# A change to a kernel

A Trainium2 kernel in raw Bass. Each change is traced through the code before it is run; then its result is given, and at the end why.

## The inputs

From the reference program:

~~~python
kernel_name = 'mk_decoder_postln_d1_seqx_r8_eb86b8'
~~~

The reference program's inputs, by name, type and shape:

~~~text
x: float32 [8, 128, 512]
ctx_4096: float32 [8, 128, 512]
mask_1x1xSxS2_ff0: float32 [1, 1, 128, 128]
L0_attn_w_in: float32 [1284, 512]
L0_attn_conv_w: float32 [768, 4]
L0_attn_conv_b: float32 [768]
L0_attn_A_log: float32 [4]
L0_attn_D: float32 [4]
L0_attn_dt_bias: float32 [4]
L0_attn_w_out: float32 [512, 512]
L0_attn_ln1_w: float32 [512]
L0_attn_ln2_w: float32 [512]
L0_attn_gate_w: float32 [1792, 512]
L0_attn_up_w: float32 [1792, 512]
L0_attn_down_w: float32 [512, 1792]
L0_xattn_Wq: float32 [4096, 512]
L0_xattn_Wk: float32 [1024, 512]
L0_xattn_Wv: float32 [1024, 512]
L0_xattn_Wo: float32 [512, 4096]
L0_xattn_q_norm_w: float32 [128]
L0_xattn_k_norm_w: float32 [128]
L0_ffn_router_w: float32 [4, 512]
L0_ffn_A: float32 [4, 16, 512]
L0_ffn_B: float32 [4, 512, 16]
~~~

## The kernel

This version passes the check below. Parts that the changes do not touch are left out, as marked.

~~~python
from contextlib import ExitStack
import concourse.bass as bass
from concourse import mybir
B, L, DM = 8, 128, 512
P = 128
KT = DM // P
HALF = 4
NTOK = HALF * L
NH, DSTATE, DCONV = 4, 128, 4
NCONV = 6
NPIECE = NCONV + NH
INTER = 1792
MLP_IT = INTER // (2 * P)
GROUPS, GH, HD = 8, 4, 128
NE, RANK = 4, 16
EPS = 1e-5
LORA_SCALE = 4.0
ATANH_TERMS = 8
def build_program(nc, x, ctx_t, mask, consts, chan, rows, w_dt, w_in, w_out, w_gu, w_dn,
                  w_q, w_kv, w_o, w_ra, w_b, out):
    fp32 = mybir.dt.float32
    f32r = mybir.dt.float32r
    bf16 = mybir.dt.bfloat16
    ALU = mybir.AluOpType
    ACT = mybir.ActivationFunctionType
    X = mybir.AxisListType.X
    ctx = ExitStack()
    with ctx:
        def sb(where, name, shape, dt=fp32):
            return where.enter_context(nc.sbuf_tensor(name, shape, dt))
        def sem(name):
            return ctx.enter_context(nc.semaphore(name))
        def f32(ap):
            return ap.bitcast(fp32)
# ... lines 35 to 37 left out
        w_hi = sb(ctx, "w_hi", [P, 5120], f32r)
        w_lo = sb(ctx, "w_lo", [P, 5120], f32r)
# ... lines 40 to 53 left out
        with ExitStack() as m:
# ... lines 55 to 58 left out
            cw = sb(m, "cw", [P, NCONV * DCONV + NCONV])
            a2 = sb(m, "a2", [P, NH])
            d2 = sb(m, "d2", [P, NH])
            dt_sb = sb(m, "dt_sb", [P, B * NH])
            sp = sb(m, "sp", [P, 7, HALF * NH])
            pre = sb(m, "pre", [P, 2, HALF, L + DCONV - 1])
            cbuf = sb(m, "cbuf", [P, 3, NTOK])
            th = sb(m, "th", [P, 3, NTOK])
            xbc = sb(m, "xbc", [P, 2, NCONV, NTOK])
            dt_row = sb(m, "dt_row", [NH, NTOK])
            diag_d = sb(m, "diag_d", [P, NH, L])
            zt = sb(m, "zt", [P, NH, B * L])
            xtok = sb(m, "xtok", [P, 2, P])
# ... lines 72 to 119 left out
        bank = [ctx.enter_context(nc.psum_tensor(f"bank{i}", [P, 512], fp32)) for i in range(8)]
# ... lines 121 to 146 left out
        setup_v, setup_a, setup_p = sem("setup_v"), sem("setup_a"), sem("setup_p")
        in_mm, conv_ev, conv_c, conv_th, conv_out = (sem("in_mm"), sem("conv_ev"), sem("conv_c"),
                                                     sem("conv_th"), sem("conv_out"))
        z_th, z_out = sem("z_th"), sem("z_out")
        dt_mm, dt_ev, dt_t = sem("dt_mm"), sem("dt_ev"), sem("dt_t")
        dt_a, dt_exp_done, dt_done, diag_done = sem("dt_a"), sem("dt_exp_done"), sem("dt_done"), sem("diag_done")
# ... lines 153 to 158 left out
        vch = sem("vch")
# ... lines 160 to 175 left out
        OUT_COL = 0
        DN_COL, GU_COL = 2048, 3072
        WKV_COL = 0
        WQ_COL = [1024, 1536, 3072, 3584]
        OUT_BANK = [6, 6, 6, 6, 6, 7, 6, 7]
        WQ_SLOT = [1, 3, 4, 5]
        WO_COL = [2048, 2560, 4096, 4608]
        RAC = NE + NE * RANK
        def kv_bank(g, n, j):
            return bank[2 + j % 2] if isinstance(g, int) and g == n == 0 else bank[2]
        def mamba_raw(p):
            return raw_b[:, (p - 4) * 512:(p - 3) * 512] if 4 <= p < 8 else raw_a[:, p % 8 * 512:(p % 8 + 1) * 512]
        @block.sync
        def _(sp_eng):
            def load_x(b):
                sp_eng.dma_start(res[:, b, :], x[b]).then_inc(ld_x[b], 16)
# ... lines 192 to 278 left out
        def _(pe):
            mm = nc.tensor.matmul
            def mm3(o, l_hi, l_lo, r_hi, r_lo, first, last):
                mm(o, l_hi, r_hi, start=first, stop=False)
                mm(o, l_hi, r_lo, start=False, stop=False)
                return mm(o, l_lo, r_hi, start=False, stop=last)
            def norm_t(i, banks):
                pe.wait_ge(n_x, i + 1)
                if i >= 2:
                    pe.wait_ge(n_lo, i - 1)
                for k in range(KT):
                    t = nc.tensor.transpose(banks[i % 2][:, k * P:(k + 1) * P],
                                            xn[:, i % 2, k * P:(k + 1) * P], ident)
                t.then_inc(n_t, 1)
            order = [(n, p) for n in range(2) for p in range(NPIECE)]
            def in_step(f):
                n, p = order[f]
                pe.wait_ge(win_l, p + 1)
                pe.wait_ge(n_lo, 4 * n + 4)
                if f >= 2:
                    pn, pp = order[f - 2]
                    if pp < NCONV:
                        pe.wait_ge(conv_ev, NCONV * pn + pp + 1)
                    else:
                        pe.wait_ge(z_out, NH * pn + pp - NCONV + 1)
                for k in range(KT):
                    c0 = p * 512 + k * P
                    tok = slice(n * NTOK, (n + 1) * NTOK)
                    t = mm3(bank[f % 2][:, :], w_hi[:, c0:c0 + P], w_lo[:, c0:c0 + P],
                            act_hi[:, k, tok], act_lo[:, k, tok], k == 0, k == KT - 1)
                t.then_inc(in_mm, 1)
            def dt_step(n):
                pe.wait_ge(dt_w, 2)
                pe.wait_ge(n_lo, 4 * n + 4)
                if n:
                    pe.wait_ge(dt_a, 1)
                for k in range(KT):
                    t = mm3(bank[6][0:NH, :], wdt_hi[:, k * NH:(k + 1) * NH], wdt_lo[:, k * NH:(k + 1) * NH],
                            act_hi[:, k, n * NTOK:(n + 1) * NTOK], act_lo[:, k, n * NTOK:(n + 1) * NTOK],
                            k == 0, k == KT - 1)
                t.then_inc(dt_mm, 1)
            def dt_turn(n):
                pe.wait_ge(dt_ev, n + 1)
                for j in range(HALF):
                    t = nc.tensor.transpose(bank[6][:, j * NH:(j + 1) * NH], dt_row[:, j * L:(j + 1) * L],
                                            ident[0:NH, 0:NH])
                t.then_inc(dt_t, 1)
            def ssm1(b):
                n, tok = b // HALF, slice(b % HALF * L, (b % HALF + 1) * L)
                pe.wait_ge(conv_out, NCONV * n + NCONV)
                if b:
                    pe.wait_ge(xt_ev, b)
                nc.tensor.transpose(bank[7][:, 0:P], xbc[:, n, 0, tok], ident).then_inc(xt_mm, 1)
                pe.wait_ge(md_done, b + 1)
                if b:
                    pe.wait_ge(exp_done, b)
                mm(bank[2][:, :], strict, md[:, b % 2, :, :], start=True, stop=True).then_inc(cum_mm, 1)
                if b >= 2:
                    pe.wait_ge(att_done, b - 1)
                mm(bank[3 + b % 2][:, :], xbc[:, n, 1, tok], xbc[:, n, 2:6, tok], start=True, stop=True).then_inc(sc_mm, 1)
            def ssm2(b):
                pe.wait_ge(att_done, b + 1)
                pe.wait_ge(xt_ev, b + 1)
                if b:
                    pe.wait_ge(y1_done, b)
                mm(bank[5][:, :], xtok[:, b % 2, :], att[:, :, :], start=True, stop=True).then_inc(y_mm, 1)
            def out_step(b):
                pe.wait_ge(wout_l, 4)
                pe.wait_ge(ylo_done, b + 1)
                if b == 5:
                    pe.wait_ge(xt_ev, 8)
                elif b:
                    pe.wait_ge(o_add, b if b < 6 else b - 1)
                for k in range(NH):
                    c0 = OUT_COL + k * 512
                    t = mm3(bank[OUT_BANK[b]][:, :], y_hi[:, b % 4, k, :], y_lo[:, b % 4, k, :],
                            w_hi[:, c0:c0 + 512], w_lo[:, c0:c0 + 512], k == 0, k == NH - 1)
                t.then_inc(o_mm, 1)
# ... lines 357 to 359 left out
            tb = (bank[0], bank[1])
            in_step(0)
            dt_step(0)
            in_step(1)
            dt_turn(0)
            for f in range(2, 6):
                in_step(f)
            for i in range(4, 8):
                norm_t(i, (bank[2], bank[3]))
                in_step(i + 2)
            dt_step(1)
            in_step(10)
            dt_turn(1)
            ssm1(0)
            in_step(11)
            ssm1(1)
            in_step(12)
            ssm2(0)
            ssm1(2)
            in_step(13)
            ssm2(1)
            ssm1(3)
            in_step(14)
            ssm2(2)
            in_step(15)
            ssm2(3)
            in_step(16)
            in_step(17)
            ssm1(4)
            in_step(18)
            ssm1(5)
            in_step(19)
            ssm2(4)
            pe.wait_ge(dt_a, 2)
            out_step(0)
            ssm1(6)
            ssm2(5)
            out_step(1)
            ssm1(7)
            ssm2(6)
            out_step(2)
            ssm2(7)
            out_step(3)
            pe.wait_ge(z_out, 8)
            for i in range(8, 12):
                norm_t(i, tb)
                out_step(i - 4)
            norm_t(12, tb)
            pe.wait_ge(y1_done, 8)
            def gu_step(c, k, n, turn=None):
                m_i = 2 * n + k
                pe.wait_ge(gu_l, 4 * c + 2 * k + 2)
# ... lines 412 to 659 left out
        def _(act):
            A = nc.scalar.activation
            def square(i):
                if i < 8:
                    act.wait_ge(ld_x[i], 16)
                else:
                    act.wait_ge(o_add, i - 7)
                if i >= 1:
                    act.wait_ge(n_ssq, i)
                A(junk[:, :], res[:, i % 8, :], ACT.Square, accum_out=stat[:, i:i + 1]).then_inc(n_ssq, 1)
            def norm_hi(i, banks):
                act.wait_ge(n_t, i + 1)
                b = i % 8
                A(act_hi[:, :, b * L:(b + 1) * L], banks[i % 2][:, :].rearrange("p (k n) -> p k n", k=KT),
                  ACT.Copy).then_inc(n_hi, 1)
            def win_hi(p):
                act.wait_ge(ld_win[p % 8], 16 * (p // 8 + 1))
                A(w_hi[:, p * 512:(p + 1) * 512], mamba_raw(p), ACT.Copy).then_inc(win_h, 1)
# ... lines 678 to 693 left out
            def in_evac(f):
                n, p = order[f]
                act.wait_ge(in_mm, f + 1)
                if p < NCONV:
                    q = NCONV * n + p
                    if q == 0:
                        act.wait_ge(setup_v, 4)
                    if q >= 2:
                        act.wait_ge(conv_c, q - 1)
                    A(pre[:, q % 2, :, DCONV - 1:], bank[f % 2][:, :].rearrange("p (s n) -> p s n", s=HALF),
                      ACT.Copy)
                    if q >= 3:
                        act.wait_ge(conv_out, q - 2)
                    A(cbuf[:, q % 3, :], bank[f % 2][:, :], ACT.Identity,
                      bias=cw[:, NCONV * DCONV + p:NCONV * DCONV + p + 1],
                      scale=cw[:, p * DCONV + DCONV - 1:p * DCONV + DCONV]).then_inc(conv_ev, 1)
                else:
                    i = NH * n + p - NCONV
                    if i >= 1:
                        act.wait_ge(z_out, i)
                    A(th[:, 0, :], bank[f % 2][:, :], ACT.Tanh, scale=0.5).then_inc(z_th, 1)
            def conv_tanh(q):
                act.wait_ge(conv_c, q + 1)
                if q >= 2:
                    act.wait_ge(conv_out, q - 1)
                A(th[:, 1 + q % 2, :], cbuf[:, q % 3, :], ACT.Tanh).then_inc(conv_th, 1)
            def dt_evac(n):
                act.wait_ge(dt_mm, n + 1)
                if n:
                    act.wait_ge(dt_t, n)
                A(dt_row[:, :], bank[6][0:NH, :], ACT.Copy).then_inc(dt_ev, 1)
            def dt_exp(n):
                act.wait_ge(dt_a, n + 1)
                A(sp[:, 2, :], sp[:, 1, :], ACT.Exp).then_inc(dt_exp_done, 1)
            def x_evac(b):
                act.wait_ge(xt_mm, b + 1)
                if b >= 2:
                    act.wait_ge(y_mm, b - 1)
                A(xtok[:, b % 2, :], bank[7][:, 0:P], ACT.Copy).then_inc(xt_ev, 1)
            def decay(b):
                act.wait_ge(cum_mm, b + 1)
                if b == 0:
                    act.wait_ge(setup_v, 4)
                if b >= 2:
                    act.wait_ge(att_done, b - 1)
                for h in range(NH):
                    t = A(em[:, b % 2, h, :], bank[2][:, h * L:(h + 1) * L], ACT.Exp, scale=a2[:, h:h + 1])
                t.then_inc(exp_done, 1)
            def y_split(b):
                act.wait_ge(y1_done, b + 1)
                if b >= 4:
                    act.wait_ge(o_mm, b - 3)
                A(y_hi[:, b % 4, :, :], yb[:, b % 2, :, :], ACT.Copy).then_inc(yhi_done, 1)
            in_evac(0)
            win_hi(4)
            dt_evac(0)
            in_evac(1)
            conv_tanh(0)
            win_hi(5)
            square(4)
            in_evac(2)
            conv_tanh(1)
            win_hi(6)
            dt_exp(0)
            square(5)
            in_evac(3)
            conv_tanh(2)
            win_hi(7)
            square(6)
            in_evac(4)
            conv_tanh(3)
            win_hi(8)
            square(7)
            in_evac(5)
            conv_tanh(4)
            norm_hi(4, nb)
            win_hi(9)
            in_evac(6)
            conv_tanh(5)
            norm_hi(5, nb)
            in_evac(7)
            norm_hi(6, nb)
            in_evac(8)
            norm_hi(7, nb)
            in_evac(9)
            dt_evac(1)
            in_evac(10)
            x_evac(0)
            decay(0)
            conv_tanh(6)
            in_evac(11)
            x_evac(1)
            decay(1)
            dt_exp(1)
            conv_tanh(7)
            in_evac(12)
            x_evac(2)
            decay(2)
            conv_tanh(8)
            y_split(0)
            in_evac(13)
            x_evac(3)
            decay(3)
            conv_tanh(9)
            y_split(1)
            in_evac(14)
            conv_tanh(10)
            y_split(2)
            in_evac(15)
            def wout_hi(k):
                if k == 0:
                    act.wait_ge(ld_wout, 16)
                    act.wait_ge(in_mm, 14)
                A(w_hi[:, OUT_COL + k * 512:OUT_COL + (k + 1) * 512], raw_b[:, k * 512:(k + 1) * 512],
                  ACT.Copy).then_inc(wout_h, 1)
            wout_hi(0)
            wout_hi(1)
            conv_tanh(11)
            y_split(3)
            in_evac(16)
            wout_hi(2)
            wout_hi(3)
            in_evac(17)
            x_evac(4)
            decay(4)
            in_evac(18)
            x_evac(5)
            decay(5)
            in_evac(19)
            tb = (bank[0], bank[1])
            def gu_hi(c, i):
                act.wait_ge(ld_gu, 16 * c + 16)
                if isinstance(c, int) and c == 0:
                    act.wait_ge(in_mm, 20)
                else:
                    act.wait_ge(gu_mm, 4 * c)
                A(w_hi[:, GU_COL + i * 512:GU_COL + (i + 1) * 512], raw_a[:, i * 512:(i + 1) * 512],
                  ACT.Copy).then_inc(gu_h, 1)
            def dn_hi(c, i):
                act.wait_ge(ld_dn, 16 * c + 16)
                if not (isinstance(c, int) and c == 0):
                    act.wait_ge(o_mm, 8 + 8 * c)
                A(w_hi[:, DN_COL + i * 512:DN_COL + (i + 1) * 512], raw_b[:, i * 512:(i + 1) * 512],
                  ACT.Copy).then_inc(dn_h, 1)
            gu_hi(0, 0)
            y_split(4)
            square(8)
            x_evac(6)
            decay(6)
            gu_hi(0, 1)
            y_split(5)
            x_evac(7)
            decay(7)
            square(9)
            gu_hi(0, 2)
            y_split(6)
            square(10)
            y_split(7)
            gu_hi(0, 3)
            for i in range(8, 12):
                square(i + 3)
                norm_hi(i, tb)
            square(15)
            norm_hi(12, tb)
            def silu(c, m_i):
                act.wait_ge(gu_mm, 4 * c + m_i + 1)
                if not (isinstance(c, int) and 4 * c + m_i < 2):
                    act.wait_ge(h_done, 4 * c + m_i - 1)
                A(sg[:, m_i % 2, :], bank[(2, 4)[m_i % 2]][:, :], ACT.Silu).then_inc(silu_done, 1)
# ... lines 863 to 1077 left out
        def _(pool):
            TT = nc.gpsimd.tensor_tensor
            def lo(dst, src, hi, done):
                TT(dst, src, f32(hi), ALU.subtract).then_inc(done, 1)
            def rsqrt(i):
                pool.wait_ge(n_var, i + 1)
                TT(rstd[:, i:i + 1], var[:, i:i + 1], pow_m[:, 0:1], ALU.pow).then_inc(n_rstd, 1)
            def win_rest(p):
                pool.wait_ge(win_h, p + 1)
                s = slice(p * 512, (p + 1) * 512)
                lo(w_lo[:, s], mamba_raw(p), w_hi[:, s], win_l)
            pool.wait_ge(setup_v, 2)
            nq = NCONV * DCONV + NCONV
            for i in range(4):
                rsqrt(i)
                if i == 3:
                    win_rest(0)
            win_rest(1)
            pool.wait_ge(setup_v, 4)
            pool.wait_ge(ld_small[0], 16)
            TT(diag_d[:, :, :], d2[:, :].unsqueeze(2).to_broadcast([P, NH, L]),
               ident.unsqueeze(1).to_broadcast([P, NH, L]), ALU.mult).then_inc(diag_done, 1)
            TT(qk_w[:, :], chan_sb[:, nq:nq + 1], chan_sb[:, nq + 1:nq + 2], ALU.mult).then_inc(setup_p, 1)
            for p in range(2, 6):
                win_rest(p)
            def decay_in(b):
                pool.wait_ge(dt_done, b // HALF + 1)
                if b == 0:
                    pool.wait_ge(ld_small[6], 16)
                if b >= 2:
                    pool.wait_ge(em_done, b - 1)
                    pool.wait_ge(cum_mm, b - 1)
                TT(md[:, b % 2, :, :], dt_sb[:, b * NH:(b + 1) * NH].unsqueeze(2).to_broadcast([P, NH, L]),
                   tri_half.unsqueeze(1).to_broadcast([P, NH, L]), ALU.mult).then_inc(md_done, 1)
            def decay_out(b):
                pool.wait_ge(exp_done, b + 1)
                TT(em[:, b % 2, :, :], em[:, b % 2, :, :], md[:, b % 2, :, :], ALU.mult).then_inc(em_done, 1)
            def y_rest(b):
                pool.wait_ge(yhi_done, b + 1)
                lo(y_lo[:, b % 4, :, :], yb[:, b % 2, :, :], y_hi[:, b % 4, :, :], ylo_done)
            for i in range(4, 8):
                rsqrt(i)
                win_rest(i + 2)
            decay_in(0)
            decay_in(1)
            def wout_rest(k):
                pool.wait_ge(wout_h, k + 1)
                s = slice(OUT_COL + k * 512, OUT_COL + (k + 1) * 512)
                lo(w_lo[:, s], raw_b[:, k * 512:(k + 1) * 512], w_hi[:, s], wout_l)
# ... lines 1127 to 1129 left out
            decay_in(3)
            decay_out(2)
            y_rest(0)
            decay_out(3)
            y_rest(1)
            decay_in(4)
            y_rest(2)
            wout_rest(0)
            wout_rest(1)
            decay_in(5)
            y_rest(3)
            wout_rest(2)
            wout_rest(3)
            def gu_rest(c, i):
                pool.wait_ge(gu_h, 4 * c + i + 1)
                s = slice(GU_COL + i * 512, GU_COL + (i + 1) * 512)
                lo(w_lo[:, s], raw_a[:, i * 512:(i + 1) * 512], w_hi[:, s], gu_l)
# ... lines 1147 to 1149 left out
                lo(w_lo[:, s], raw_b[:, i * 512:(i + 1) * 512], w_hi[:, s], dn_l)
            decay_out(4)
            decay_in(6)
            decay_out(5)
            decay_in(7)
            gu_rest(0, 0)
            y_rest(4)
            decay_out(6)
            rsqrt(8)
            y_rest(5)
            decay_out(7)
            gu_rest(0, 1)
            rsqrt(9)
            gu_rest(0, 2)
            y_rest(6)
            rsqrt(10)
            y_rest(7)
            gu_rest(0, 3)
            for i in range(11, 16):
                rsqrt(i)
            def add_x(b):
                pool.wait_ge(ld_xre[b // HALF], 16)
                pool.wait_ge(n_x, 9 + b)
                TT(res[:, b, :], res[:, b, :], xre[:, b, :], ALU.add).then_inc(x_add, 1)
# ... lines 1174 to 1272 left out
        def _(dve):
            V = nc.vector
            TT, STT, TS = V.tensor_tensor, V.scalar_tensor_tensor, V.tensor_scalar
            count = [0]
            def link(ins):
                count[0] += 1
                ins.then_inc(vch, 1)
                dve.wait_ge(vch, count[0])
            def lo(dst, src, hi, done):
                TT(dst, src, f32(hi), ALU.subtract).then_inc(done, 1)
            def rms_var(i):
                dve.wait_ge(n_ssq, i + 1)
                TS(var[:, i:i + 1], stat[:, i:i + 1], 1.0 / DM, EPS, ALU.mult, ALU.add).then_inc(n_var, 1)
            def rms_x(i):
                dve.wait_ge(n_rstd, i + 1)
                if i == 0:
                    dve.wait_ge(ld_small[1], 16)
                if i >= 2:
                    dve.wait_ge(n_t, i - 1)
                STT(xn[:, i % 2, :], res[:, i % 8, :], rstd[:, i:i + 1],
                    row_sb[:, i // 8 * DM:(i // 8 + 1) * DM], ALU.mult, ALU.mult).then_inc(n_x, 1)
            def norm_lo(i, banks):
                dve.wait_ge(n_hi, i + 1)
                b = i % 8
                lo(act_lo[:, :, b * L:(b + 1) * L], banks[i % 2][:, :].rearrange("p (k n) -> p k n", k=KT),
                   act_hi[:, :, b * L:(b + 1) * L], n_lo)
            nb = (bank[2], bank[3])
            V.memset(pre[:, :, :, :], 0.0).then_inc(setup_v, 1)
            V.memset(pow_m[:, :], -0.5).then_inc(setup_v, 1)
            rms_var(0)
            rms_var(1)
# ... lines 1304 to 1319 left out
            dve.wait_ge(setup_a, 1)
            TS(a2[:, :], a2[:, :], -2.0, None, ALU.mult)
            V.tensor_copy(sp[:, 6, 0:NH], row_sb[:, 2 * DM + 2 * NH:2 * DM + 3 * NH]).then_inc(setup_v, 1)
            def conv(q, beside=None):
                p = q % NCONV
                dve.wait_ge(conv_ev, q + 1)
                c = cbuf[:, q % 3, :].rearrange("p (s n) -> p s n", s=HALF)
                for k in (2, 1, 0):
                    t = STT(c, pre[:, q % 2, :, k:k + L], cw[:, p * DCONV + k:p * DCONV + k + 1], c,
                            ALU.mult, ALU.add)
                    if k == 0:
                        t.then_inc(conv_c, 1)
                    elif k == 1 and beside:
                        count[0] += 1
                        t.then_inc(vch, 1)
                        last_tap = count[0]
                        beside[0](beside[1])
                        dve.wait_ge(vch, last_tap)
                    else:
                        link(t)
            def conv_silu(q):
                dve.wait_ge(conv_th, q + 1)
                STT(xbc[:, q // NCONV, q % NCONV, :], th[:, 1 + q % 2, :], 1.0, cbuf[:, q % 3, :],
                    ALU.add, ALU.mult).then_inc(conv_out, 1)
            def z_silu(i):
                n, h = i // NH, i % NH
                f = NPIECE * n + NCONV + h
                dve.wait_ge(z_th, i + 1)
                STT(zt[:, h, n * NTOK:(n + 1) * NTOK], th[:, 0, :], 1.0, bank[f % 2][:, :], ALU.add, ALU.mult)\
                    .then_inc(z_out, 1)
            def dt_in(n):
                dve.wait_ge(dt_t, n + 1)
                bias = sp[:, 6, 0:NH].unsqueeze(1).to_broadcast([P, HALF, NH])
                link(TT(sp[:, 0, :].rearrange("p (b h) -> p b h", h=NH),
                        bank[6][:, 0:HALF * NH].rearrange("p (b h) -> p b h", h=NH), bias, ALU.add))
                link(TS(sp[:, 1, :], sp[:, 0, :], 0.0, None, ALU.min))
                link(TS(sp[:, 0, :], sp[:, 0, :], 0.0, None, ALU.max))
                link(TT(sp[:, 3, :], sp[:, 1, :], sp[:, 0, :], ALU.subtract))
                V.tensor_copy(sp[:, 1, :], sp[:, 3, :]).then_inc(dt_a, 1)
            def dt_out(n):
                dve.wait_ge(dt_exp_done, n + 1)
                link(TS(sp[:, 3, :], sp[:, 2, :], 2.0, None, ALU.add))
                link(V.reciprocal(sp[:, 4, :], sp[:, 3, :]))
                link(TT(sp[:, 3, :], sp[:, 2, :], sp[:, 4, :], ALU.mult))
                link(TT(sp[:, 4, :], sp[:, 3, :], sp[:, 3, :], ALU.mult))
                link(TS(sp[:, 5, :], sp[:, 4, :], 2.0 / (2 * ATANH_TERMS + 1), None, ALU.mult))
                for k in range(ATANH_TERMS - 1, 0, -1):
                    link(STT(sp[:, 5, :], sp[:, 5, :], 2.0 / (2 * k + 1), sp[:, 4, :], ALU.add, ALU.mult))
                link(STT(sp[:, 5, :], sp[:, 5, :], 2.0, sp[:, 3, :], ALU.add, ALU.mult))
                TT(dt_sb[:, n * HALF * NH:(n + 1) * HALF * NH], sp[:, 5, :], sp[:, 0, :], ALU.add)\
                    .then_inc(dt_done, 1)
            def att_mul(b):
                dve.wait_ge(em_done, b + 1)
                dve.wait_ge(sc_mm, b + 1)
                if b:
                    dve.wait_ge(y_mm, b)
                else:
                    dve.wait_ge(diag_done, 1)
                link(TT(att[:, :, :], em[:, b % 2, :, :], bank[3 + b % 2][:, :].rearrange("p (h n) -> p h n", h=NH),
                        ALU.mult))
                TT(att[:, :, :], att[:, :, :], diag_d[:, :, :], ALU.add).then_inc(att_done, 1)
            def y_out(b):
                dve.wait_ge(y_mm, b + 1)
                if b >= 2:
                    dve.wait_ge(ylo_done, b - 1)
                dve.wait_ge(z_out, NH * (b // HALF) + NH)
                TT(yb[:, b % 2, :, :], zt[:, :, b * L:(b + 1) * L],
                   bank[5][:, :].rearrange("p (h n) -> p h n", h=NH), ALU.mult).then_inc(y1_done, 1)
            def add_res(i, b, o):
                dve.wait_ge(o_mm, i + 1)
                TT(res[:, b, :], res[:, b, :], bank[o][:, :], ALU.add).then_inc(o_add, 1)
            tb = (bank[0], bank[1])
            conv(0)
            conv(1)
            conv_silu(0)
            dt_in(0)
            conv(2)
            conv_silu(1)
            rms_var(4)
            conv(3)
            conv_silu(2)
            rms_x(4)
            rms_var(5)
            conv(4)
            conv_silu(3)
            rms_x(5)
            rms_var(6)
            conv(5)
            norm_lo(4, nb)
            conv_silu(4)
            rms_x(6)
            rms_var(7)
            z_silu(0)
            conv_silu(5)
            norm_lo(5, nb)
            rms_x(7)
            z_silu(1)
            norm_lo(6, nb)
            z_silu(2)
            norm_lo(7, nb)
            z_silu(3)
            dt_out(0)
            conv(6)
            dt_in(1)
            conv_silu(6)
            att_mul(0)
            conv(7)
            att_mul(1)
            conv_silu(7)
            conv(8, (y_out, 0))
            att_mul(2)
            y_out(1)
            conv_silu(8)
            conv(9)
            att_mul(3)
            y_out(2)
            conv_silu(9)
            conv(10, (y_out, 3))
            dt_out(1)
            conv_silu(10)
            conv(11)
            conv_silu(11)
            z_silu(4)
            z_silu(5)
            att_mul(4)
            z_silu(6)
            z_silu(7)
            att_mul(5)
            y_out(4)
            add_res(0, 0, OUT_BANK[0])
            rms_var(8)
            y_out(5)
            att_mul(6)
            add_res(1, 1, OUT_BANK[1])
            rms_x(8)
            rms_var(9)
            y_out(6)
            att_mul(7)
            add_res(2, 2, OUT_BANK[2])
            rms_x(9)
            rms_var(10)
            y_out(7)
            add_res(3, 3, OUT_BANK[3])
            rms_x(10)
            rms_var(11)
            norm_lo(8, tb)
            add_res(4, 4, OUT_BANK[4])
            rms_x(11)
            rms_var(12)
            norm_lo(9, tb)
            add_res(5, 5, OUT_BANK[5])
            rms_var(13)
            norm_lo(10, tb)
            rms_x(12)
            add_res(6, 6, OUT_BANK[6])
            rms_var(14)
            norm_lo(11, tb)
            rms_x(13)
            add_res(7, 7, OUT_BANK[7])
            rms_var(15)
# ... lines 1480 to 1735 left out
_OUT = ((B, L, DM), "float32")
def kernel(x, ctx_4096, mask_1x1xSxS2_ff0, L0_attn_w_in, L0_attn_conv_w, L0_attn_conv_b, L0_attn_A_log,
# ... lines 1738 to 1748 left out
    cut = [0, 512, 1280, 1284]
# ... lines 1750 to 1782 left out
    args = {k: nc.dram_tensor(f"in_{k}", v.shape, mybir.dt.from_np(v.dtype), kind="ExternalInput").ap()
            for k, v in arrays.items()}
    o = nc.dram_tensor("out_0", _OUT[0], mybir.dt.float32, kind="ExternalOutput").ap()
# ... lines 1786 to 1789 left out
~~~

## The check

Each version is built for the chip and then run in the instruction-level simulator with its race detector on. The run must end, and the outputs must be finite and agree with the reference within bounds. A version can fail by a data race, a semaphore race, a deadlock, NaN or inf, wrong values, a read of memory that it has not written, or a refusal by the build. The simulator fills memory that was never written with NaN and refuses most reads of bytes that still belong to an earlier tile. The race detector takes semaphore waits and drains, with what follows from them, as order. Queue order serves between TensorE's matmuls and transposes, except in the row-tile case below; on another engine it does not order a compute instruction's write after an earlier compute instruction's read, whatever the distance. It also counts as data races, when nothing orders them, two engines on one PSUM bank and 32-partition quadrant, reads included; two matmuls from different row tiles of one tiling mode into one bank and quadrant; and two Pool instructions in which different Q7 cores both read or both write the same 16 partitions, the cores being counted from each operand's start partition. A wait on an engine's compute instruction covers its earlier compute instructions. Most reads of SBUF or PSUM bytes last written under another tensor's name are refused, padding included.

## Change 1, to the kernel above

~~~diff
--- before.py
+++ after.py
@@ -60,12 +60,11 @@
             a2 = sb(m, "a2", [P, NH])
             d2 = sb(m, "d2", [P, NH])
             dt_sb = sb(m, "dt_sb", [P, B * NH])
-            sp = sb(m, "sp", [P, 7, HALF * NH])
-            pre = sb(m, "pre", [P, 2, HALF, L + DCONV - 1])
+            sp = sb(m, "sp", [P, 7, B * NH])
             cbuf = sb(m, "cbuf", [P, 3, NTOK])
             th = sb(m, "th", [P, 3, NTOK])
             xbc = sb(m, "xbc", [P, 2, NCONV, NTOK])
-            dt_row = sb(m, "dt_row", [NH, NTOK])
+            dt_row = sb(m, "dt_row", [NH, B * L])
             diag_d = sb(m, "diag_d", [P, NH, L])
             zt = sb(m, "zt", [P, NH, B * L])
             xtok = sb(m, "xtok", [P, 2, P])
@@ -178,6 +177,7 @@
         WKV_COL = 0
         WQ_COL = [1024, 1536, 3072, 3584]
         OUT_BANK = [6, 6, 6, 6, 6, 7, 6, 7]
+        IN_BANK = [4, 5, 0, 1, 4, 5, 0, 1, 4, 5, 0, 1, 6, 0, 1, 6, 0, 1, 0, 1]
         WQ_SLOT = [1, 3, 4, 5]
         WO_COL = [2048, 2560, 4096, 4608]
         RAC = NE + NE * RANK
@@ -295,32 +295,35 @@
                 n, p = order[f]
                 pe.wait_ge(win_l, p + 1)
                 pe.wait_ge(n_lo, 4 * n + 4)
-                if f >= 2:
-                    pn, pp = order[f - 2]
+                if f == 12:
+                    pe.wait_ge(dt_ev, 2)
+                elif f >= 4:
+                    before = max(e for e in range(f) if IN_BANK[e] == IN_BANK[f])
+                    pn, pp = order[before]
                     if pp < NCONV:
-                        pe.wait_ge(conv_ev, NCONV * pn + pp + 1)
+                        pe.wait_ge(conv_c, NCONV * pn + pp + 1)
                     else:
                         pe.wait_ge(z_out, NH * pn + pp - NCONV + 1)
                 for k in range(KT):
                     c0 = p * 512 + k * P
                     tok = slice(n * NTOK, (n + 1) * NTOK)
-                    t = mm3(bank[f % 2][:, :], w_hi[:, c0:c0 + P], w_lo[:, c0:c0 + P],
+                    t = mm3(bank[IN_BANK[f]][:, :], w_hi[:, c0:c0 + P], w_lo[:, c0:c0 + P],
                             act_hi[:, k, tok], act_lo[:, k, tok], k == 0, k == KT - 1)
                 t.then_inc(in_mm, 1)
             def dt_step(n):
                 pe.wait_ge(dt_w, 2)
                 pe.wait_ge(n_lo, 4 * n + 4)
                 if n:
-                    pe.wait_ge(dt_a, 1)
+                    pe.wait_ge(dt_ev, 1)
                 for k in range(KT):
                     t = mm3(bank[6][0:NH, :], wdt_hi[:, k * NH:(k + 1) * NH], wdt_lo[:, k * NH:(k + 1) * NH],
                             act_hi[:, k, n * NTOK:(n + 1) * NTOK], act_lo[:, k, n * NTOK:(n + 1) * NTOK],
                             k == 0, k == KT - 1)
                 t.then_inc(dt_mm, 1)
-            def dt_turn(n):
-                pe.wait_ge(dt_ev, n + 1)
-                for j in range(HALF):
-                    t = nc.tensor.transpose(bank[6][:, j * NH:(j + 1) * NH], dt_row[:, j * L:(j + 1) * L],
+            def dt_turn():
+                pe.wait_ge(dt_ev, 2)
+                for b in range(B):
+                    t = nc.tensor.transpose(bank[7][:, b * NH:(b + 1) * NH], dt_row[:, b * L:(b + 1) * L],
                                             ident[0:NH, 0:NH])
                 t.then_inc(dt_t, 1)
             def ssm1(b):
@@ -328,6 +331,8 @@
                 pe.wait_ge(conv_out, NCONV * n + NCONV)
                 if b:
                     pe.wait_ge(xt_ev, b)
+                else:
+                    pe.wait_ge(dt_a, 1)
                 nc.tensor.transpose(bank[7][:, 0:P], xbc[:, n, 0, tok], ident).then_inc(xt_mm, 1)
                 pe.wait_ge(md_done, b + 1)
                 if b:
@@ -335,19 +340,25 @@
                 mm(bank[2][:, :], strict, md[:, b % 2, :, :], start=True, stop=True).then_inc(cum_mm, 1)
                 if b >= 2:
                     pe.wait_ge(att_done, b - 1)
+                elif b:
+                    pe.wait_ge(z_out, 3)
                 mm(bank[3 + b % 2][:, :], xbc[:, n, 1, tok], xbc[:, n, 2:6, tok], start=True, stop=True).then_inc(sc_mm, 1)
             def ssm2(b):
                 pe.wait_ge(att_done, b + 1)
                 pe.wait_ge(xt_ev, b + 1)
                 if b:
                     pe.wait_ge(y1_done, b)
+                else:
+                    pe.wait_ge(z_out, 4)
                 mm(bank[5][:, :], xtok[:, b % 2, :], att[:, :, :], start=True, stop=True).then_inc(y_mm, 1)
             def out_step(b):
                 pe.wait_ge(wout_l, 4)
                 pe.wait_ge(ylo_done, b + 1)
                 if b == 5:
                     pe.wait_ge(xt_ev, 8)
-                elif b:
+                elif b == 0:
+                    pe.wait_ge(conv_c, 2 * NCONV)
+                else:
                     pe.wait_ge(o_add, b if b < 6 else b - 1)
                 for k in range(NH):
                     c0 = OUT_COL + k * 512
@@ -360,50 +371,55 @@
             tb = (bank[0], bank[1])
             in_step(0)
             dt_step(0)
-            in_step(1)
-            dt_turn(0)
-            for f in range(2, 6):
-                in_step(f)
-            for i in range(4, 8):
-                norm_t(i, (bank[2], bank[3]))
-                in_step(i + 2)
+            for i in range(4):
+                norm_t(4 + i, (bank[2], bank[3]))
+                in_step(1 + i)
+            in_step(5)
             dt_step(1)
+            in_step(6)
+            dt_turn()
+            in_step(7)
+            in_step(8)
+            in_step(9)
+            ssm1(0)
             in_step(10)
-            dt_turn(1)
-            ssm1(0)
+            ssm1(1)
             in_step(11)
-            ssm1(1)
-            in_step(12)
             ssm2(0)
             ssm1(2)
-            in_step(13)
+            in_step(12)
             ssm2(1)
             ssm1(3)
+            in_step(13)
+            ssm2(2)
             in_step(14)
-            ssm2(2)
+            ssm2(3)
             in_step(15)
-            ssm2(3)
             in_step(16)
             in_step(17)
+            out_step(0)
             ssm1(4)
             in_step(18)
+            out_step(1)
             ssm1(5)
             in_step(19)
             ssm2(4)
-            pe.wait_ge(dt_a, 2)
-            out_step(0)
+            out_step(2)
             ssm1(6)
             ssm2(5)
-            out_step(1)
+            pe.wait_ge(z_out, 8)
+            norm_t(8, tb)
+            out_step(3)
             ssm1(7)
+            norm_t(9, tb)
             ssm2(6)
-            out_step(2)
+            out_step(4)
             ssm2(7)
-            out_step(3)
-            pe.wait_ge(z_out, 8)
-            for i in range(8, 12):
-                norm_t(i, tb)
-                out_step(i - 4)
+            norm_t(10, tb)
+            out_step(5)
+            norm_t(11, tb)
+            out_step(6)
+            out_step(7)
             norm_t(12, tb)
             pe.wait_ge(y1_done, 8)
             def gu_step(c, k, n, turn=None):
@@ -697,21 +713,17 @@
                 if p < NCONV:
                     q = NCONV * n + p
                     if q == 0:
-                        act.wait_ge(setup_v, 4)
-                    if q >= 2:
-                        act.wait_ge(conv_c, q - 1)
-                    A(pre[:, q % 2, :, DCONV - 1:], bank[f % 2][:, :].rearrange("p (s n) -> p s n", s=HALF),
-                      ACT.Copy)
+                        act.wait_ge(setup_v, 3)
                     if q >= 3:
                         act.wait_ge(conv_out, q - 2)
-                    A(cbuf[:, q % 3, :], bank[f % 2][:, :], ACT.Identity,
+                    A(cbuf[:, q % 3, :], bank[IN_BANK[f]][:, :], ACT.Identity,
                       bias=cw[:, NCONV * DCONV + p:NCONV * DCONV + p + 1],
                       scale=cw[:, p * DCONV + DCONV - 1:p * DCONV + DCONV]).then_inc(conv_ev, 1)
                 else:
                     i = NH * n + p - NCONV
                     if i >= 1:
                         act.wait_ge(z_out, i)
-                    A(th[:, 0, :], bank[f % 2][:, :], ACT.Tanh, scale=0.5).then_inc(z_th, 1)
+                    A(th[:, 0, :], bank[IN_BANK[f]][:, :], ACT.Tanh, scale=0.5).then_inc(z_th, 1)
             def conv_tanh(q):
                 act.wait_ge(conv_c, q + 1)
                 if q >= 2:
@@ -719,11 +731,9 @@
                 A(th[:, 1 + q % 2, :], cbuf[:, q % 3, :], ACT.Tanh).then_inc(conv_th, 1)
             def dt_evac(n):
                 act.wait_ge(dt_mm, n + 1)
-                if n:
-                    act.wait_ge(dt_t, n)
-                A(dt_row[:, :], bank[6][0:NH, :], ACT.Copy).then_inc(dt_ev, 1)
-            def dt_exp(n):
-                act.wait_ge(dt_a, n + 1)
+                A(dt_row[:, n * NTOK:(n + 1) * NTOK], bank[6][0:NH, :], ACT.Copy).then_inc(dt_ev, 1)
+            def dt_exp():
+                act.wait_ge(dt_a, 1)
                 A(sp[:, 2, :], sp[:, 1, :], ACT.Exp).then_inc(dt_exp_done, 1)
             def x_evac(b):
                 act.wait_ge(xt_mm, b + 1)
@@ -733,7 +743,7 @@
             def decay(b):
                 act.wait_ge(cum_mm, b + 1)
                 if b == 0:
-                    act.wait_ge(setup_v, 4)
+                    act.wait_ge(setup_v, 3)
                 if b >= 2:
                     act.wait_ge(att_done, b - 1)
                 for h in range(NH):
@@ -744,61 +754,61 @@
                 if b >= 4:
                     act.wait_ge(o_mm, b - 3)
                 A(y_hi[:, b % 4, :, :], yb[:, b % 2, :, :], ACT.Copy).then_inc(yhi_done, 1)
+            square(4)
+            square(5)
             in_evac(0)
+            norm_hi(4, nb)
             win_hi(4)
             dt_evac(0)
             in_evac(1)
+            norm_hi(5, nb)
             conv_tanh(0)
             win_hi(5)
-            square(4)
+            square(6)
             in_evac(2)
+            norm_hi(6, nb)
             conv_tanh(1)
             win_hi(6)
-            dt_exp(0)
-            square(5)
+            square(7)
             in_evac(3)
+            norm_hi(7, nb)
             conv_tanh(2)
             win_hi(7)
-            square(6)
             in_evac(4)
             conv_tanh(3)
             win_hi(8)
-            square(7)
             in_evac(5)
             conv_tanh(4)
-            norm_hi(4, nb)
+            dt_evac(1)
             win_hi(9)
             in_evac(6)
             conv_tanh(5)
-            norm_hi(5, nb)
+            dt_exp()
             in_evac(7)
-            norm_hi(6, nb)
             in_evac(8)
-            norm_hi(7, nb)
             in_evac(9)
-            dt_evac(1)
-            in_evac(10)
             x_evac(0)
             decay(0)
+            in_evac(10)
+            x_evac(1)
+            decay(1)
             conv_tanh(6)
             in_evac(11)
-            x_evac(1)
-            decay(1)
-            dt_exp(1)
-            conv_tanh(7)
-            in_evac(12)
             x_evac(2)
             decay(2)
-            conv_tanh(8)
+            conv_tanh(7)
             y_split(0)
-            in_evac(13)
+            in_evac(12)
             x_evac(3)
             decay(3)
+            conv_tanh(8)
+            y_split(1)
+            in_evac(13)
             conv_tanh(9)
-            y_split(1)
+            y_split(2)
             in_evac(14)
             conv_tanh(10)
-            y_split(2)
+            y_split(3)
             in_evac(15)
             def wout_hi(k):
                 if k == 0:
@@ -809,16 +819,17 @@
             wout_hi(0)
             wout_hi(1)
             conv_tanh(11)
-            y_split(3)
             in_evac(16)
             wout_hi(2)
             wout_hi(3)
             in_evac(17)
             x_evac(4)
             decay(4)
+            square(8)
             in_evac(18)
             x_evac(5)
             decay(5)
+            square(9)
             in_evac(19)
             tb = (bank[0], bank[1])
             def gu_hi(c, i):
@@ -835,24 +846,27 @@
                     act.wait_ge(o_mm, 8 + 8 * c)
                 A(w_hi[:, DN_COL + i * 512:DN_COL + (i + 1) * 512], raw_b[:, i * 512:(i + 1) * 512],
                   ACT.Copy).then_inc(dn_h, 1)
+            y_split(4)
             gu_hi(0, 0)
-            y_split(4)
-            square(8)
             x_evac(6)
             decay(6)
+            square(10)
+            y_split(5)
             gu_hi(0, 1)
-            y_split(5)
+            norm_hi(8, tb)
             x_evac(7)
             decay(7)
-            square(9)
+            square(11)
+            norm_hi(9, tb)
+            y_split(6)
             gu_hi(0, 2)
-            y_split(6)
-            square(10)
             y_split(7)
+            square(12)
+            norm_hi(10, tb)
             gu_hi(0, 3)
-            for i in range(8, 12):
-                square(i + 3)
-                norm_hi(i, tb)
+            square(13)
+            norm_hi(11, tb)
+            square(14)
             square(15)
             norm_hi(12, tb)
             def silu(c, m_i):
@@ -1086,22 +1100,30 @@
                 pool.wait_ge(win_h, p + 1)
                 s = slice(p * 512, (p + 1) * 512)
                 lo(w_lo[:, s], mamba_raw(p), w_hi[:, s], win_l)
-            pool.wait_ge(setup_v, 2)
+            pool.wait_ge(setup_v, 1)
             nq = NCONV * DCONV + NCONV
             for i in range(4):
                 rsqrt(i)
                 if i == 3:
                     win_rest(0)
             win_rest(1)
-            pool.wait_ge(setup_v, 4)
+            pool.wait_ge(setup_v, 3)
             pool.wait_ge(ld_small[0], 16)
             TT(diag_d[:, :, :], d2[:, :].unsqueeze(2).to_broadcast([P, NH, L]),
                ident.unsqueeze(1).to_broadcast([P, NH, L]), ALU.mult).then_inc(diag_done, 1)
             TT(qk_w[:, :], chan_sb[:, nq:nq + 1], chan_sb[:, nq + 1:nq + 2], ALU.mult).then_inc(setup_p, 1)
-            for p in range(2, 6):
+            rsqrt(4)
+            win_rest(2)
+            rsqrt(5)
+            win_rest(3)
+            win_rest(4)
+            rsqrt(6)
+            win_rest(5)
+            rsqrt(7)
+            for p in range(6, 10):
                 win_rest(p)
             def decay_in(b):
-                pool.wait_ge(dt_done, b // HALF + 1)
+                pool.wait_ge(dt_done, 1)
                 if b == 0:
                     pool.wait_ge(ld_small[6], 16)
                 if b >= 2:
@@ -1115,9 +1137,6 @@
             def y_rest(b):
                 pool.wait_ge(yhi_done, b + 1)
                 lo(y_lo[:, b % 4, :, :], yb[:, b % 2, :, :], y_hi[:, b % 4, :, :], ylo_done)
-            for i in range(4, 8):
-                rsqrt(i)
-                win_rest(i + 2)
             decay_in(0)
             decay_in(1)
             def wout_rest(k):
@@ -1130,14 +1149,14 @@
             decay_in(3)
             decay_out(2)
             y_rest(0)
+            decay_in(4)
             decay_out(3)
             y_rest(1)
-            decay_in(4)
+            decay_in(5)
             y_rest(2)
             wout_rest(0)
+            y_rest(3)
             wout_rest(1)
-            decay_in(5)
-            y_rest(3)
             wout_rest(2)
             wout_rest(3)
             def gu_rest(c, i):
@@ -1150,22 +1169,24 @@
                 lo(w_lo[:, s], raw_b[:, i * 512:(i + 1) * 512], w_hi[:, s], dn_l)
             decay_out(4)
             decay_in(6)
+            rsqrt(8)
             decay_out(5)
             decay_in(7)
+            rsqrt(9)
+            y_rest(4)
             gu_rest(0, 0)
-            y_rest(4)
             decay_out(6)
-            rsqrt(8)
+            rsqrt(10)
             y_rest(5)
+            gu_rest(0, 1)
             decay_out(7)
-            gu_rest(0, 1)
-            rsqrt(9)
+            rsqrt(11)
+            y_rest(6)
             gu_rest(0, 2)
-            y_rest(6)
-            rsqrt(10)
             y_rest(7)
+            rsqrt(12)
             gu_rest(0, 3)
-            for i in range(11, 16):
+            for i in range(13, 16):
                 rsqrt(i)
             def add_x(b):
                 pool.wait_ge(ld_xre[b // HALF], 16)
@@ -1297,7 +1318,6 @@
                 lo(act_lo[:, :, b * L:(b + 1) * L], banks[i % 2][:, :].rearrange("p (k n) -> p k n", k=KT),
                    act_hi[:, :, b * L:(b + 1) * L], n_lo)
             nb = (bank[2], bank[3])
-            V.memset(pre[:, :, :, :], 0.0).then_inc(setup_v, 1)
             V.memset(pow_m[:, :], -0.5).then_inc(setup_v, 1)
             rms_var(0)
             rms_var(1)
@@ -1320,21 +1340,17 @@
             dve.wait_ge(setup_a, 1)
             TS(a2[:, :], a2[:, :], -2.0, None, ALU.mult)
             V.tensor_copy(sp[:, 6, 0:NH], row_sb[:, 2 * DM + 2 * NH:2 * DM + 3 * NH]).then_inc(setup_v, 1)
-            def conv(q, beside=None):
-                p = q % NCONV
+            def conv(q):
+                n, p = q // NCONV, q % NCONV
                 dve.wait_ge(conv_ev, q + 1)
                 c = cbuf[:, q % 3, :].rearrange("p (s n) -> p s n", s=HALF)
+                raw = bank[IN_BANK[NPIECE * n + p]][:, :].rearrange("p (s n) -> p s n", s=HALF)
                 for k in (2, 1, 0):
-                    t = STT(c, pre[:, q % 2, :, k:k + L], cw[:, p * DCONV + k:p * DCONV + k + 1], c,
-                            ALU.mult, ALU.add)
+                    late = DCONV - 1 - k
+                    t = STT(c[:, :, late:], raw[:, :, 0:L - late], cw[:, p * DCONV + k:p * DCONV + k + 1],
+                            c[:, :, late:], ALU.mult, ALU.add)
                     if k == 0:
                         t.then_inc(conv_c, 1)
-                    elif k == 1 and beside:
-                        count[0] += 1
-                        t.then_inc(vch, 1)
-                        last_tap = count[0]
-                        beside[0](beside[1])
-                        dve.wait_ge(vch, last_tap)
                     else:
                         link(t)
             def conv_silu(q):
@@ -1345,19 +1361,19 @@
                 n, h = i // NH, i % NH
                 f = NPIECE * n + NCONV + h
                 dve.wait_ge(z_th, i + 1)
-                STT(zt[:, h, n * NTOK:(n + 1) * NTOK], th[:, 0, :], 1.0, bank[f % 2][:, :], ALU.add, ALU.mult)\
+                STT(zt[:, h, n * NTOK:(n + 1) * NTOK], th[:, 0, :], 1.0, bank[IN_BANK[f]][:, :], ALU.add, ALU.mult)\
                     .then_inc(z_out, 1)
-            def dt_in(n):
-                dve.wait_ge(dt_t, n + 1)
-                bias = sp[:, 6, 0:NH].unsqueeze(1).to_broadcast([P, HALF, NH])
+            def dt_in():
+                dve.wait_ge(dt_t, 1)
+                bias = sp[:, 6, 0:NH].unsqueeze(1).to_broadcast([P, B, NH])
                 link(TT(sp[:, 0, :].rearrange("p (b h) -> p b h", h=NH),
-                        bank[6][:, 0:HALF * NH].rearrange("p (b h) -> p b h", h=NH), bias, ALU.add))
+                        bank[7][:, 0:B * NH].rearrange("p (b h) -> p b h", h=NH), bias, ALU.add))
                 link(TS(sp[:, 1, :], sp[:, 0, :], 0.0, None, ALU.min))
                 link(TS(sp[:, 0, :], sp[:, 0, :], 0.0, None, ALU.max))
                 link(TT(sp[:, 3, :], sp[:, 1, :], sp[:, 0, :], ALU.subtract))
                 V.tensor_copy(sp[:, 1, :], sp[:, 3, :]).then_inc(dt_a, 1)
-            def dt_out(n):
-                dve.wait_ge(dt_exp_done, n + 1)
+            def dt_out():
+                dve.wait_ge(dt_exp_done, 1)
                 link(TS(sp[:, 3, :], sp[:, 2, :], 2.0, None, ALU.add))
                 link(V.reciprocal(sp[:, 4, :], sp[:, 3, :]))
                 link(TT(sp[:, 3, :], sp[:, 2, :], sp[:, 4, :], ALU.mult))
@@ -1366,8 +1382,7 @@
                 for k in range(ATANH_TERMS - 1, 0, -1):
                     link(STT(sp[:, 5, :], sp[:, 5, :], 2.0 / (2 * k + 1), sp[:, 4, :], ALU.add, ALU.mult))
                 link(STT(sp[:, 5, :], sp[:, 5, :], 2.0, sp[:, 3, :], ALU.add, ALU.mult))
-                TT(dt_sb[:, n * HALF * NH:(n + 1) * HALF * NH], sp[:, 5, :], sp[:, 0, :], ALU.add)\
-                    .then_inc(dt_done, 1)
+                TT(dt_sb[:, :], sp[:, 5, :], sp[:, 0, :], ALU.add).then_inc(dt_done, 1)
             def att_mul(b):
                 dve.wait_ge(em_done, b + 1)
                 dve.wait_ge(sc_mm, b + 1)
@@ -1389,91 +1404,90 @@
                 dve.wait_ge(o_mm, i + 1)
                 TT(res[:, b, :], res[:, b, :], bank[o][:, :], ALU.add).then_inc(o_add, 1)
             tb = (bank[0], bank[1])
+            for i in (4, 5):
+                rms_var(i)
+                rms_x(i)
             conv(0)
+            norm_lo(4, nb)
             conv(1)
+            norm_lo(5, nb)
             conv_silu(0)
-            dt_in(0)
+            rms_var(6)
+            rms_x(6)
             conv(2)
+            norm_lo(6, nb)
             conv_silu(1)
-            rms_var(4)
+            rms_var(7)
+            rms_x(7)
             conv(3)
+            norm_lo(7, nb)
             conv_silu(2)
-            rms_x(4)
-            rms_var(5)
             conv(4)
             conv_silu(3)
-            rms_x(5)
-            rms_var(6)
             conv(5)
-            norm_lo(4, nb)
             conv_silu(4)
-            rms_x(6)
-            rms_var(7)
             z_silu(0)
+            dt_in()
             conv_silu(5)
-            norm_lo(5, nb)
-            rms_x(7)
             z_silu(1)
-            norm_lo(6, nb)
+            dt_out()
             z_silu(2)
-            norm_lo(7, nb)
             z_silu(3)
-            dt_out(0)
+            att_mul(0)
             conv(6)
-            dt_in(1)
             conv_silu(6)
-            att_mul(0)
+            att_mul(1)
             conv(7)
-            att_mul(1)
+            y_out(0)
             conv_silu(7)
-            conv(8, (y_out, 0))
             att_mul(2)
+            conv(8)
             y_out(1)
             conv_silu(8)
+            att_mul(3)
             conv(9)
-            att_mul(3)
             y_out(2)
             conv_silu(9)
-            conv(10, (y_out, 3))
-            dt_out(1)
+            conv(10)
+            y_out(3)
             conv_silu(10)
             conv(11)
             conv_silu(11)
             z_silu(4)
             z_silu(5)
+            add_res(0, 0, OUT_BANK[0])
             att_mul(4)
+            rms_var(8)
             z_silu(6)
-            z_silu(7)
-            att_mul(5)
-            y_out(4)
-            add_res(0, 0, OUT_BANK[0])
-            rms_var(8)
-            y_out(5)
-            att_mul(6)
             add_res(1, 1, OUT_BANK[1])
             rms_x(8)
+            att_mul(5)
             rms_var(9)
-            y_out(6)
-            att_mul(7)
+            z_silu(7)
+            y_out(4)
             add_res(2, 2, OUT_BANK[2])
             rms_x(9)
             rms_var(10)
-            y_out(7)
+            att_mul(6)
+            y_out(5)
+            norm_lo(8, tb)
             add_res(3, 3, OUT_BANK[3])
             rms_x(10)
             rms_var(11)
-            norm_lo(8, tb)
+            att_mul(7)
+            norm_lo(9, tb)
+            y_out(6)
+            rms_x(11)
             add_res(4, 4, OUT_BANK[4])
-            rms_x(11)
+            y_out(7)
             rms_var(12)
-            norm_lo(9, tb)
+            norm_lo(10, tb)
             add_res(5, 5, OUT_BANK[5])
             rms_var(13)
-            norm_lo(10, tb)
+            norm_lo(11, tb)
             rms_x(12)
             add_res(6, 6, OUT_BANK[6])
             rms_var(14)
-            norm_lo(11, tb)
             rms_x(13)
             add_res(7, 7, OUT_BANK[7])
             rms_var(15)
~~~

### Trace

1. The diff, in order.
 - `sp` grows to [P,7,32], `pre` goes, `dt_row` becomes [4,1024].
 - `IN_BANK` gives each of 20 `in_step` calls a bank among 4, 5, 0, 1, 6.
 - `in_step`, `dt_step`, `dt_turn`, `ssm1`, `ssm2` and `out_step` change banks and waits (`conv_c`, `z_out`, `dt_ev`, `dt_a`).
 - The PE order changes: `norm_t(4..7)` move up, and `out_step` and `norm_t(8..9)` interleave with `ssm`.
 - ACT: the copy into `pre` goes, `setup_v` 4 becomes 3, `dt_evac` fills half of `dt_row`, `dt_exp` runs once, the order changes.
 - Pool: `setup_v` 2 becomes 1 and 4 becomes 3, `dt_done` 1 serves all, the order changes.
 - DVE: the `pre` memset goes, `conv` reads PSUM, `dt_in` and `dt_out` run once, the order changes.

2. Space. `pre` frees 2·4·131·4 = 4192 B; `sp` adds 448 B and `dt_row` 2048 B. The sum falls by 1696 B.

3. Does each `in_step` find its bank free? f=0..3 take banks 4, 5, 0, 1 first, after `n_lo` 4. f=4 (bank 4, before=0) waits `conv_c` 1; f=5 waits 2; f=6 and 7 wait 3 and 4; f=8 (bank 4, before=4) waits 5; f=9 waits 6. f=10 (bank 0, before=6, a z piece) waits `z_out` 1; f=11 waits 2. f=12 (bank 6) waits `dt_ev` 2, the last read of the dt matmul output. f=13, 14, 15 wait `conv_c` 7, 8, 9; f=16, 17 wait 10, 11; f=18, 19 wait `z_out` 5, 6. Each names the last DVE reader, and that reader came after ACT through `conv_ev` or `z_th`. No two engines meet there.

4. Banks shared with the SSM. `ssm1(0)` uses bank 7 after `dt_a` 1, so `dt_in` has read it. Its banks 2 and 3 last held `norm_t(6)` and `norm_t(7)`; `conv_out` 6 comes from `conv_silu(5)`, issued after `norm_lo(7)`, and `dt_step(1)` already waited `n_lo` 8. `ssm1(1)` writes bank 4, last f=8, z index 2: `z_out` 3 closes it. `ssm2(0)` writes bank 5, last f=9, z index 3: `z_out` 4.

5. Output banks. `out_step(0)` writes bank 6, last f=15, q=11: `conv_c` 12 matches `2 * NCONV`. `out_step(5)` needs bank 7 and waits `xt_ev` 8; steps 6 and 7 wait `o_add` 5 and 6, the additions of steps 4 and 5. `norm_t(8)` needs bank 0 (f=18) and `norm_t(9)` bank 1 (f=19), both behind `z_out` 8.

6. Weights under an earlier `out_step(0)`. It reads columns 0..2047, pieces 0 to 3. `wout_hi(0)` waits `in_mm` 14, so f=13 (n=1, p=3) has ended. Pieces 8 and 9, used by f=18 and 19, lie at 4096 and up, untouched until `gu_hi` waits `in_mm` 20.

7. Is the convolution the same? The old tap read `pre[k+t]`, which is x[t-(3-k)] with zeros before. The new one adds raw[0:L-late] into c[late:], late = 3-k, per sequence. For k=0, columns 3..127 receive 0..124. Columns below `late` correctly receive nothing. Each STT has one PSUM tensor input; the PSUM page in the Trainium skill allows one. Output and SBUF input are the same pattern, and taps are linked by `vch`.

8. `cbuf` reuse: `in_evac` for q≥3 waits `conv_out` q-2, so `conv_silu(q-3)` has ended. The dropped `conv_c` wait served only `pre`. `th[1+q%2]` keeps its `conv_out` wait.

9. dt. `dt_row` columns 0..511 are written by `dt_evac(0)`, 512..1023 by `dt_evac(1)`. `dt_turn` waits `dt_ev` 2 and writes 8 blocks of 4 columns; `dt_in` reads columns 0..31, all written. `sp[:, 6, 0:4]` was written earlier on DVE; the `vch` waits in the `conv` calls cover it before `dt_in`. `dt_out` writes `sp[3]` after `tensor_copy` read it: `dt_exp_done` follows `dt_a`. `dt_sb` has 32 columns, matching.

10. `setup_v`. Formerly four increments, one in left-out lines; the first was the `pre` memset. All four printed waits drop by one, and `pow_m` is now value 1. Any unprinted wait on it is not guessed at.

11. Can the first phase hang? `square(4)`, `square(5)` lead to `rms_var(4)`, Pool `rsqrt(4)`, `rms_x(4)`; `rms_x(5)` needs `n_t` 4 from the left-out transposes. Then `norm_t(4)`, `in_step(1)`, `norm_t(5)`. DVE reaches `conv_silu(0)`, needing `conv_tanh(0)`, which ACT issues after `norm_hi(5)`. `square(6)` follows; `rsqrt(6)` lies behind `win_rest(4)`, needing `win_h` 5, already issued as `win_hi(4)`. `rsqrt(7)` needs `win_h` 6, from `win_hi(5)` before `square(7)`. `rms_x(7)` releases `norm_t(7)`; `in_step(3)` precedes it and feeds `in_evac(3)`, whose `conv_out` 1 exists. No cycle.

12. Middle. `dt_step(1)` needs `n_lo` 8, given by `norm_lo(7)`. `dt_in` needs `dt_turn`, behind `in_step(6)` (`conv_c` 3). ACT `dt_exp` follows `conv_tanh(5)`, whose `conv_c` 6 precedes `dt_in`. `in_evac(7..9)` need `z_out` 1..3; `z_silu(1)` lies before `dt_out`, the others after it. `att_mul(1)` needs `y_mm` 1; PE reaches `ssm2(0)` after `in_step(11)` (`z_out` 2). Pool `decay_in(4)` needs `em_done` 3 from its own `decay_out(2)`, and `decay_in(5)` needs 4 from `decay_out(3)`, both earlier.

13. Late part. `out_step(0)` needs `wout_l` 4: `wout_hi(3)` precedes `in_evac(17)`, and Pool's y_rest(3) has `y_split(3)` before it. `add_res(0)` follows `z_silu(5)`, fed by `in_evac(17)`. `square(8)` follows `decay(4)`; `rms_var(8)` follows `att_mul(4)`, fed by `decay_out(4)`. `z_silu(7)` needs `in_step(19)`, which waits only `z_out` 6. `norm_lo(8)` comes after `y_out(5)`; ACT's `norm_hi(8)` comes after `y_split(5)`, which needs that `y_out`. `ssm2(7)` needs `att_done` 8, and `att_mul(7)` needs `y_mm` 7 from `ssm2(6)`. `rms_var(12)` needs `square(12)`, after `y_split(7)`, after `y_out(7)`, which precedes it. `norm_t(12)` needs `n_x` 13 and `n_lo` 11. All met.

14. Reuse under the new order. `y_split(4)` waits `o_mm` 1 and so covers Pool's and PE's readers of slot 0. `y_out` waits `ylo_done` b-1. `md` waits `em_done` and `cum_mm`. `norm_hi(8)` overwrites `act_hi` tokens 0..127 after `n_t` 9, behind `in_step(19)` on PE. `add_res(b)` writes `res` after `o_mm`, which follows the transposes of the `xn` that `rms_x` wrote.

15. Could shifted addresses matter? Later tensors may reuse the mamba region, and their first writers are partly left out. PE's `y1_done` 8, with `out_step(7)` before it, covers the mamba readers for work behind `gu_step`, except those of `row_sb`, which `rms_x(13)` and the later `rms_x` calls still read; left-out loads cannot be judged.

16. Forecast: no printed line yields a fault. The riskiest new access is DVE's tap reading the matmul bank while PE returns to it, closed by `pe.wait_ge(conv_c, ...)`. The residual doubt is in left-out lines and shifted addresses. A pass is expected.

Verdict before the run: it passes the check (chance of passing: 80 in 100).

### Result

The version passed the check. It also gave the right result on a Trainium2 chip.

## Why change 1 passed

A near version deadlocked:

~~~text
DeadlockException: Deadlock detected!
simulate(): machine quiescent with 16 timeline(s) still parked — deadlock:
  core 0 I-2989: parked on SemWait { wait: SyncWait { sync_type: semaphore, id: 191, ant_name: Some("y1_done"), wait_mode: sem_ge_imm, wait_value: Some(8), wait_reg: None }, receive_overhead_ns: 4 }
  core 0 I-3925: parked on SemWait { wait: SyncWait { sync_type: semaphore, id: 192, ant_name: Some("yhi_done"), wait_mode: sem_ge_imm, wait_value: Some(8), wait_reg: None }, receive_overhead_ns: 35 }
[cut]
~~~

From that version to this one:

~~~diff
--- before.py
+++ after.py
@@ -1480,6 +1480,6 @@
             rms_x(11)
             add_res(4, 4, OUT_BANK[4])
+            y_out(7)
             rms_var(12)
-            y_out(7)
             norm_lo(10, tb)
             add_res(5, 5, OUT_BANK[5])
~~~

The easiest place to break is the interleaved tail, where ACT and DVE each wait on the other. On ACT `y_split(7)` stands before `square(12)`. `y_split(b)` waits `act.wait_ge(y1_done, b + 1)`, so 8, which only `y_out(7)` brings. On DVE `rms_var(12)` waits `dve.wait_ge(n_ssq, i + 1)`, so 13, which `square(12)` brings. DVE must therefore issue `y_out(7)` before `rms_var(12)`, and this version does.

The near version has `rms_var(12)` first: DVE waits for `square(12)`, ACT waits in `y_split(7)` for `y_out(7)`, which is queued behind DVE's wait. The message shows a wait for `y1_done` 8 (likely `y_split(7)`, since by the code PE would still be held in `out_step(7)` on `ylo_done` 8, ahead of its own `y1_done` wait) and one for `yhi_done` 8 (likely Pool's `y_rest(7)`). The chain, in which a wait holds everything behind it on its engine, comes from the code's wait counts and queue orders; the message confirms the stall.

The other real risk, PE refilling a bank that `conv` still reads, is closed in `in_step` by `pe.wait_ge(conv_c, NCONV * pn + pp + 1)` and in `out_step(0)`, on bank 6, by `pe.wait_ge(conv_c, 2 * NCONV)`. Bank 6 at f=12 rests on `dt_ev` 2, and bank 7 in `ssm1(0)` on `dt_a` 1.

The trace in hindsight. The forecast was right. Step 13 decided it: "after y_split(7), after y_out(7), which precedes it" is the chain that the near version breaks.

False words:
- Step 3, "Each names the last DVE reader": f=12 waits `dt_ev` 2, which ACT's `dt_evac(1)` brings.
- Step 12, "the others after": of the sources of `z_out` 1..3, `z_silu(0)` stands before `dt_in()` and so before `dt_out()`; only `z_silu(2)` comes after.
- Step 13, "which waits only `z_out` 6": `in_step(19)` also waits `win_l` 10 and `n_lo` 8.

None changes the verdict. Steps 10, 11 and 15 leaned partly on left-out lines; the passing run settles their doubts for the simulator, and the separate chip run gave the right result.

To carry over. When work of two stages is interleaved on several in-order engines, follow each wait to its increment and check what stands ahead of that increment on its own queue. Here `y_out(7)` had to precede `rms_var(12)` because ACT runs `y_split(7)` before `square(12)`.
